# A change to a kernel

A Trainium2 kernel in Tile for eight cores. Each change is traced through the code before it is run; then its result is given, and at the end why.

## The inputs

From the reference program:

~~~python
kernel_name = 'mk_seq_postln_d1_jaxref_r2_bc0283'
_drawn_inputs = setup_float32
def setup_float32(seed: int=0):
    np.random.seed(seed)
    _w = jnp.asarray
    def _L0_attn_setup():
        import jax, jax.numpy as jnp
        import numpy as np
        import math
        HIDDEN = 512
        N_HEADS = 16
        HEAD = HIDDEN // N_HEADS
        key = jax.random.key(0)
        k1, k2, k3 = jax.random.split(key, 3)
        encodings = jax.random.normal(k1, (2, 1024, HIDDEN), dtype=jnp.float32)
        W_attn = jax.random.normal(k2, (HIDDEN, 3 * HIDDEN), dtype=jnp.float32) * 0.02
        b_attn = jnp.zeros((3 * HIDDEN,), dtype=jnp.float32)
        W_out = jax.random.normal(k3, (HIDDEN, HIDDEN), dtype=jnp.float32) * 0.02
        b_out = jnp.zeros((HIDDEN,), dtype=jnp.float32)
        return {'encodings': encodings, 'W_attn': W_attn, 'b_attn': b_attn, 'W_out': W_out, 'b_out': b_out}
    _L0_attn_in = _L0_attn_setup()
    def _L0_ffn_setup():
        import jax, jax.numpy as jnp
        import numpy as np
        CAPACITY_FACTOR = 0.5
        key = jax.random.key(0)
        ks = jax.random.split(key, 5)
        B, S, D, F = (4, 2048, 512, 2048)
        scale_in = 1.0 / np.sqrt(D)
        scale_ff = 1.0 / np.sqrt(F)
        return {'hidden_states': jax.random.normal(ks[0], (B, S, D), dtype=jnp.float32), 'w_router': jax.random.normal(ks[1], (D,), dtype=jnp.float32) * scale_in, 'W1': jax.random.normal(ks[2], (D, F), dtype=jnp.float32) * scale_in, 'b1': jnp.zeros((F,), dtype=jnp.float32), 'W2': jax.random.normal(ks[3], (F, D), dtype=jnp.float32) * scale_ff, 'b2': jnp.zeros((D,), dtype=jnp.float32)}
    _L0_ffn_in = _L0_ffn_setup()
    _d = {'L0_attn_encodings': _L0_attn_in['encodings'], 'L0_attn_W_attn': _L0_attn_in['W_attn'], 'L0_attn_b_attn': _L0_attn_in['b_attn'], 'L0_attn_W_out': _L0_attn_in['W_out'], 'L0_attn_b_out': _L0_attn_in['b_out'], 'L0_ffn_w_router': _L0_ffn_in['w_router'], 'L0_ffn_W1': _L0_ffn_in['W1'], 'L0_ffn_b1': _L0_ffn_in['b1'], 'L0_ffn_W2': _L0_ffn_in['W2'], 'L0_ffn_b2': _L0_ffn_in['b2']}
    _x0 = _d['L0_attn_encodings']
    _d['L0_attn_encodings'] = jax.random.normal(jax.random.fold_in(jax.random.key(0), 1), (8, 1024, 512), dtype=_x0.dtype)
    del _x0
    return _d
def setup_float32(seed=0):
    import zlib
    import numpy as np
    out = dict(_drawn_inputs(seed))
    spreads = {'L0_attn_b_attn': (0.0, 0.1),
     'L0_attn_b_out': (0.0, 0.1),
     'L0_ffn_b1': (0.0, 0.513),
     'L0_ffn_b2': (0.0, 0.358)}
    factors = {'L0_attn_W_attn': 2.955}
    for name, (base, spread) in spreads.items():
        noise = np.random.default_rng([zlib.crc32(name.encode()), seed]).standard_normal(out[name].shape)
        drawn = base * np.exp(spread * noise) if base else spread * noise
        out[name] = jnp.asarray(drawn.astype(out[name].dtype))
    for name, factor in factors.items():
        out[name] = (out[name] * factor).astype(out[name].dtype)
    return out
def setup_inputs():
    return {k: jnp.asarray(v).astype(jnp.bfloat16) for k, v in setup_float32(0).items()}
~~~

## The kernel

This version passes the check below. Parts that the changes do not touch are left out, as marked.

~~~python
import math
from collections import deque
from contextlib import ExitStack
from concourse import bass, mybir
from concourse.libnrt import CoreAddress, get_dma_mask_from_physical, logical_to_physical_core_id
BF = mybir.dt.bfloat16
F32 = mybir.dt.float32
F16 = mybir.dt.float16
I32 = mybir.dt.int32
U32 = mybir.dt.uint32
AF = mybir.ActivationFunctionType
ALU = mybir.AluOpType
AX = mybir.AxisListType
ENG = mybir.EngineType
P = 128
B, S, D, F = 8, 1024, 512, 2048
H, HD = 16, 32
KD = D // P
NT = S // P
CW = 256
NCH = S // CW
FT = F // P
KSEL = S // 2
NW = KSEL // P
NE = 6
SURE = KSEL - (NT - NE) * P
EPS = 1e-5
NEAR = 5
DENSE = 6
WIN = {1: [(0, 64), (64, 192), (192, 320), (320, 448)], 2: [(448, 576), (576, 704)],
       3: [(704, 832), (832, 960), (960, 1024)]}
XR = D + 2
def input_shard_spec():
    return {"L0_attn_encodings": (("core_a", "core_b", "hbm"), None, None)}
def route(arm):
    r = arm.logical % 8
    root = logical_to_physical_core_id(arm.logical - r, arm.node_id_4)
    to = CoreAddress.from_physical(root)
    return r, dict(pid=to.pnc, routing_id=to.rid,
                   dma_engine_mask=get_dma_mask_from_physical(arm.pa.phys, root))
def arrivals(arm, ranks):
    root = logical_to_physical_core_id(arm.logical, arm.node_id_4)
    return sum(get_dma_mask_from_physical(
        logical_to_physical_core_id(arm.logical + r, arm.node_id_4), root).bit_count() for r in ranks)
def kernel(tc, ins, outs):
# ... lines 46 to 54 left out
    fin = {w: nc.dram_tensor(f"fin{w}", [S, D], BF) for w in WIN}
    bas = nc.dram_tensor("bas", [S, D], BF)
    x1d = nc.dram_tensor("x1d", [S, D], BF)
    es = ExitStack()
    cst = es.enter_context(tc.sbuf_pool(name="cst", bufs=1))
    wrk = es.enter_context(tc.sbuf_pool(name="wrk", bufs=2))
    psS = es.enter_context(tc.psum_pool(name="psS", bufs=3))
    psA = es.enter_context(tc.psum_pool(name="psA", bufs=1))
    psF = es.enter_context(tc.psum_pool(name="psF", bufs=1))
    es_att = ExitStack()
    att = es_att.enter_context(tc.sbuf_pool(name="att", bufs=1))
    es_ep = ExitStack()
    ep = es_ep.enter_context(tc.sbuf_pool(name="ep", bufs=12))
    def sc(name, shape, dt):
        return cst.tile(shape, dt, name=name)
    def sa(name, shape, dt):
        return att.tile(shape, dt, name=name)
# ... lines 72 to 78 left out
    QK = sa("QK", [P, 2, KD, S], BF)
    V = sa("V", [P, NT, H, HD + 1], BF)
# ... lines 81 to 85 left out
    def load_wa(n0):
        nc.sync.dma_start(out=Wa[:, :, n0:n0 + CW], in_=wav[:, :, n0:n0 + CW])
# ... lines 88 to 119 left out
    bhl = sc("bhl", [P, 2, D], BF)
    ones = sc("ones", [P, P], BF)
    nc.vector.memset(ones[:], 1.0)
    nc.vector.memset(V[:, :, :, HD:HD + 1], 1.0)
    iof = wrk.tile([P, KSEL], F32, name="iof", tag="xr")
    nc.gpsimd.iota(iof[:], pattern=[[1, KSEL]], base=0, channel_multiplier=0,
                   allow_small_or_imprecise_dtypes=True)
    ioh = sc("ioh", [P, KSEL], F16)
    nc.vector.tensor_scalar(ioh[:], iof[:], -1024.0, None, ALU.add)
# ... lines 129 to 134 left out
    nc.gpsimd.iota(pidx[:, :, 0], pattern=[[1, NT]], base=0, channel_multiplier=0,
                   allow_small_or_imprecise_dtypes=True)
    nc.gpsimd.iota(pidx[:, :, 1], pattern=[[0, NT]], base=0, channel_multiplier=1,
                   allow_small_or_imprecise_dtypes=True)
    nc.vector.tensor_copy(pay[:, :, 0:2], pidx[:])
    nwsum = sc("nwsum", [P, 1], F32)
# ... lines 141 to 146 left out
    R = sc("R", [P, NT, H], F32)
    s_col = sc("s_col", [P, NT], F32)
    C = sc("C", [P, NT, CW], BF)
    cnt = sc("cnt", [P, NT], F32)
    rank = sc("rank", [P, NT], F32)
    PM = sc("PM", [P, NT, KSEL], BF)
# ... lines 153 to 156 left out
    info = {}
    for w in range(NW):
        info[w] = (sc(f"gate{w}", [P, 1], F32), sc(f"idx{w}", [P, 1], I32), sc(f"xs{w}", [P, D], BF),
                   sc(f"xsT{w}", [P, KD, P], BF))
    turn = [0, True]
    def bank(shape, dt, name):
        turn[0] ^= 1
        if turn[0] and turn[1]:
            return psA.tile(shape, dt, name=name, tag="a")
        return psF.tile(shape, dt, name=name, tag="f")
    def load_xT(t):
        pt = bank([P, 2, KD, P], BF, "ptx")
        for i in range(2):
            for d in range(KD):
                nc.tensor.transpose(pt[:, i, d, :], xn[:, t + i, d * P:(d + 1) * P], idb[:])
        for i in range(2):
            nc.vector.tensor_copy(xT[:, :, (t + i) * P:(t + i + 1) * P], pt[:, i, :, :])
    def qk_mm(ps, g, c0):
        for which in range(2):
            for d in range(KD):
                nc.tensor.matmul(ps[:, which * CW:(which + 1) * CW],
                                 Wa[:, d, which * D + g * P: which * D + (g + 1) * P],
                                 xT[:, d, c0:c0 + CW], start=(d == 0), stop=(d == KD - 1))
    def qk_out(ps, g, c0):
        nc.vector.tensor_tensor(QK[:, :, g, c0:c0 + CW], ps.rearrange("p (w c) -> p w c", w=2),
                                bT[:, g:g + 5:4].unsqueeze(2).to_broadcast([P, 2, CW]), ALU.add)
    def qk(g, j):
        ps = bank([P, 512], F32, "psqm")
        qk_mm(ps[:], g, j * CW)
        qk_out(ps[:], g, j * CW)
    def v_mm(ps, t):
        for d in range(KD):
            nc.tensor.matmul(ps, xT[:, d, t * P:(t + 1) * P], Wa[:, d, 2 * D:3 * D],
                             start=(d == 0), stop=(d == KD - 1))
    def vproj(t):
        ps = bank([P, 512], F32, "psv")
        v_mm(ps[:], t)
        nc.vector.tensor_copy(V[:, t, :, 0:HD], ps[:].rearrange("p (h e) -> p h e", h=H))
    scale = 1.0 / math.sqrt(HD)
    E = {}
    def score_unit(j, g, u):
        c0 = j * CW
        diag = u == j
        st = [psS.tile([P, 2, 512], F32, name=f"ps{a}", tag="s") for a in range(2)]
        for kk in range(2):
            kt = 2 * u + kk
            q0 = P if (diag and kk) else 0
            w = CW - q0
            for h in range(4):
                hs = slice(HD * h, HD * (h + 1))
                nc.tensor.matmul(st[h // 2][:, h % 2, kk * CW: kk * CW + w],
                                 QK[hs, 1, g, kt * P:(kt + 1) * P], QK[hs, 0, g, c0 + q0:c0 + CW],
                                 start=True, stop=True)
        n = 384 if diag else 512
        for a in range(2):
            e = ep.tile([P, 2, 512], BF, name="e", tag="e")
# ... lines 213 to 218 left out
    AV = {}
    def av_group(j, g, part=None):
# ... lines 221 to 226 left out
        for i, (u, kk, qi, h) in enumerate(todo):
            if part is not None and (part == 1) != (u == us[-1]):
                continue
            off = CW if (u == j and kk == 1) else kk * CW + qi * P
            nc.tensor.matmul(av[:, qi, h, :], E[j, g, u, h // 2][:, h % 2, off:off + P],
                             V[:, 2 * u + kk, 4 * g + h, :], start=(i == 0),
                             stop=(i == len(todo) - 1), skip_group_check=True)
        if part == 0:
            return
# ... lines 236 to 240 left out
    on, OT, rs, mv, sr = {}, {}, {}, {}, {}
    def o_transpose(j, g0=0, g1=KD):
        pt = bank([P, g1 - g0, 2, P], BF, "pto")
        for g in range(g0, g1):
            for qi in range(2):
                nc.tensor.transpose(pt[:, g - g0, qi, :], on[j][:, qi, g * P:(g + 1) * P], idb[:])
        nc.vector.tensor_copy(OT[j][:, g0:g1, :].rearrange("p g c -> p (g c)"),
                              pt[:].rearrange("p g q c -> p (g q c)"))
    xrs = {}
    def resid(j):
        for t in (2 * j, 2 * j + 1):
            xrs[t] = wrk.tile([P, D], F32, name="xr", tag="xr")
            nc.gpsimd.tensor_tensor(xrs[t][:], xn[:, t, :], bias[:], ALU.add)
    def out_proj(j, qi):
        if qi == 0:
            mv[j] = wrk.tile([P, 2, 2], F32, name="mv", tag="mv")
        t = 2 * j + qi
        ps = bank([P, 512], F32, "pso")
        xr = xrs[t]
        for g in range(KD):
            nc.tensor.matmul(ps[:], OT[j][:, g, qi * P:(qi + 1) * P], Wo[:, g, :],
                             start=(g == 0), stop=(g == KD - 1))
        r = wrk.tile([P, D], F32, name="r", tag="r", bufs=4)
        rs[j, qi] = r[:]
        nc.vector.tensor_tensor(r[:], ps[:], xr[:], ALU.add)
    def stats(j, qi):
        st = wrk.tile([P, 6], F32, name="st", tag="st")
        nc.vector.bn_stats(st[:], rs[j, qi])
        nc.vector.bn_aggr(mv[j][:, qi, :], st[:])
    def res_begin(ps, t):
        nc.tensor.matmul(ps, idb[:], xn[:, t, :], start=True, stop=False)
        for i in range(2):
            nc.tensor.matmul(ps, e0[:], bhl[:, i, :], start=False, stop=False)
    looks = []
    def res_end(j, qi, ps, other_bank=()):
        for g in range(KD):
            i = nc.tensor.matmul(ps, OT[j][:, g, qi * P:(qi + 1) * P], Wo[:, g, :],
                                 start=False, stop=(g == KD - 1))
            for o in other_bank:
                tc.declare_no_dep(i.ins, o.ins, reason="another bank")
        rs[j, qi] = ps
    def res_stats(j, *qis):
        if j not in mv:
            mv[j] = wrk.tile([P, 2, 2], F32, name="mv", tag="mv")
        for qi in qis:
            st = wrk.tile([P, 6], F32, name="st", tag="st")
            looks.append(nc.vector.bn_stats(st[:], rs[j, qi]))
            nc.vector.bn_aggr(mv[j][:, qi, :], st[:])
    def raw_mm(j, ps):
        for qi in range(2):
            t = 2 * j + qi
            for g in range(KD):
                nc.tensor.matmul(ps[:, qi, 0:3], OT[j][:, g, qi * P:(qi + 1) * P], wow3[:, g, :],
                                 start=(g == 0), stop=(g == KD - 1))
            for d in range(KD):
                nc.tensor.matmul(ps[:, qi, 3:4], xT[:, d, t * P:(t + 1) * P], bTb[:, 28 + d:29 + d],
                                 start=(d == 0), stop=(d == KD - 1))
    def raw_out(j, ps):
        if j not in sr:
            sr[j] = wrk.tile([P, 2], F32, name="sr", tag="sr")
        nc.vector.reduce_sum(sr[j][:], ps[:], axis=AX.X)
    def raw_scores(j):
        ps = bank([P, 2, 4], F32, "pss")
        raw_mm(j, ps)
        raw_out(j, ps)
    last = {}
    def last_rows():
        for qi in range(2):
            res_begin(last["r"][:, qi, :], NT - 2 + qi)
        for qi in range(2):
            res_end(NCH - 1, qi, last["r"][:, qi, :])
        raw_mm(NCH - 1, last["s"])
    def keep(t0, t1, src):
        for t in range(t0, t1):
            for w in WIN:
                a, b = max(t * P, WIN[w][0][0]) - t * P, min(t * P + P, WIN[w][-1][1]) - t * P
                if a < b:
                    nc.sync.dma_start(out=fin[w][t * P + a:t * P + b, :], in_=src[a:b, t - t0, :])
        for to in (bas[:, :], out[0]):
            own.append(nc.sync.dma_start(out=to[t0 * P:t1 * P, :].rearrange("(t p) d -> p t d", p=P),
                                         in_=src[:, 0:t1 - t0, :]))
    own = []
    x1r = x1d[:, :].rearrange("(t p) d -> p t d", p=P)
    rstd_, nb_ = {}, {}
    def norm_a(j):
        mean, var = mv[j][:, :, 0], mv[j][:, :, 1]
        t1 = wrk.tile([P, 2], F32, name="t1", tag="t1")
        rstd_[j] = wrk.tile([P, 2], F32, name="rstd", tag="rstd")
        nb_[j] = wrk.tile([P, 2], F32, name="nb", tag="nb")
        nc.vector.tensor_scalar(t1[:], var, EPS, None, ALU.add)
        nc.gpsimd.tensor_tensor(rstd_[j][:], t1[:], mhalf[:], ALU.pow)
        nc.vector.scalar_tensor_tensor(nb_[j][:], mean, nwsum[:], sr[j][:], ALU.mult, ALU.add)
    def norm_s(j):
        nc.vector.scalar_tensor_tensor(s_col[:, 2 * j:2 * j + 2], nb_[j][:], cb[:], rstd_[j][:], ALU.add, ALU.mult)
    def norm_b(j, act):
        mean, var, rstd = mv[j][:, :, 0], mv[j][:, :, 1], rstd_[j]
        a = wrk.tile([P, 2], F32, name="a", tag="a")
        t2 = wrk.tile([P, 2], F32, name="t2", tag="t2")
        nm = wrk.tile([P, 2], F32, name="nm", tag="nm")
        nb1 = wrk.tile([P, 2], F32, name="nb1", tag="nb1")
        nb2 = wrk.tile([P, 2], F32, name="nb2", tag="nb2")
        base = wrk.tile([P, 2, D], BF, name="base", tag="base")
        if act:
            nc.gpsimd.tensor_scalar(nm[:], mean, -1.0, None, ALU.mult)
            nc.gpsimd.tensor_tensor(nb1[:], nm[:], rstd[:], ALU.mult)
            for qi in range(2):
                nc.scalar.activation(x1b[:, 2 * j + qi, :], rs[j, qi], AF.Identity,
                                     bias=nb1[:, qi:qi + 1], scale=rstd[:, qi:qi + 1])
        else:
            for qi in range(2):
                nc.vector.tensor_scalar(x1b[:, 2 * j + qi, :], rs[j, qi], mean[:, qi:qi + 1],
# ... lines 352 to 360 left out
        for qi in range(2):
            if act:
                nc.scalar.activation(base[:, qi, :], rs[j, qi], AF.Identity,
                                     bias=nb2[:, qi:qi + 1], scale=a[:, qi:qi + 1])
            else:
                nc.gpsimd.tensor_scalar(base[:, qi, :], rs[j, qi], a[:, qi:qi + 1], nb2[:, qi:qi + 1],
                                        ALU.mult, ALU.add)
        keep(2 * j, 2 * j + 2, base)
    def compare(j):
        pr = bank([P, 2, P], F32, "psr")
        for qi in range(2):
            nc.tensor.transpose(pr[:, qi, :], s_col[:, 2 * j + qi:2 * j + qi + 1].to_broadcast([P, P]), idf[:])
        if j < NCH - 1:
            s2 = wrk.tile([P, 2, P], F32, name="s2", tag="s2")
            nc.vector.tensor_copy(s2[:], pr[:])
            pr = s2
        ahead[j] = pr
# ... lines 378 to 382 left out
        def both(u):
            nc.vector.tensor_scalar(C[:, u, :], prf, s_col[:, u:u + 1], None, ALU.is_le, ALU.add,
                                    accum_out=cnt[:, u:u + 1])
        def first():
            nc.vector.tensor_scalar(C[:, a, P:], pr[:, 1, :], s_col[:, a:a + 1], None, ALU.is_le, ALU.add,
                                    accum_out=cnt[:, a:a + 1])
        def own_tile(i, u):
            dd = C[:, u, i * P:(i + 1) * P]
            nc.vector.scalar_tensor_tensor(dd, pr[:, i, :], s_col[:, u:u + 1], tri[:], ALU.is_le, ALU.mult)
            nc.vector.scalar_tensor_tensor(dd, pr[:, i, :], s_col[:, u:u + 1], dd, ALU.is_lt, ALU.max)
# ... lines 393 to 395 left out
    def ranks(j):
        a, b = 2 * j, 2 * j + 1
        rp = bank([P, 2], F32, "rp")
        for i in range(2):
            us = [a + k for k in range(i + 1)] + list(range(a))
            for n, u in enumerate(us):
                nc.tensor.matmul(rp[:, i:i + 1], C[:, u, i * P:(i + 1) * P], ones[:, 0:1],
                                 start=(n == 0), stop=(n == len(us) - 1))
        if a:
            nc.vector.scalar_tensor_tensor(rank[:, 0:a], rank[:, 0:a], float(2 * P), cnt[:, 0:a],
# ... lines 406 to 408 left out
    def setup_a():
        pb = bank([P, 512], F32, "psb")
        for g in range(KD):
            nc.tensor.matmul(pb[:], bTb[:, 8 + g:9 + g].to_broadcast([P, P]), Wo[:, g, :],
                             start=(g == 0), stop=(g == KD - 1))
        nc.vector.tensor_tensor(bias[:], pb[:], bob[:], ALU.add)
    def setup_b():
        nc.vector.tensor_copy(bhl[:, 0, :], bias[:])
        nc.vector.tensor_tensor(bhl[:, 1, :], bias[:], bhl[:, 0, :], ALU.subtract)
    junk = sc("junk", [P, D], BF)
    def setup_c():
        nc.vector.reduce_sum(nwsum[:], wrb[:], axis=AX.X)
        nc.vector.tensor_scalar(nwsum[:], nwsum[:], -1.0, None, ALU.mult)
        nc.vector.scalar_tensor_tensor(junk[:], bias[:], 1.0, wrb[:], ALU.mult, ALU.mult, accum_out=cb[:])
    def setup_w(g):
        nc.vector.scalar_tensor_tensor(junk[:], Wo[:, g, :], 1.0, wrb[:], ALU.mult, ALU.mult,
                                       accum_out=wow[:, g:g + 1])
    def setup_z():
        for i in range(3):
            nc.vector.tensor_copy(wow3[:, :, i], wow[:])
            if i < 2:
                nc.vector.tensor_tensor(wow[:], wow[:], wow3[:, :, i], ALU.subtract)
    def gates(t0, t1):
        nc.scalar.activation(gt[:, t0:t1], s_col[:, t0:t1], AF.Tanh, scale=0.5)
    def pays(t0, t1):
        g = gt[:, t0:t1]
        nc.vector.tensor_scalar(g, g, 0.25, 0.25, ALU.mult, ALU.add)
        nc.vector.tensor_copy(pay[:, t0:t1, 2], g)
        nc.vector.tensor_tensor(pay[:, t0:t1, 3], g, pay[:, t0:t1, 2], ALU.subtract)
    def places(sel, n):
        pp_ = bank([P, NT], F32, "pp_")
        nc.tensor.matmul(pp_[:, 0:n], tri[:], sel[:, 0:n], start=True, stop=False)
        for t in range(n - 1):
            nc.tensor.matmul(pp_[:, t + 1:n], ones[:], sel[:, t:t + 1].to_broadcast([P, n - 1 - t]),
                             start=False, stop=(t == n - 2))
        nc.vector.scalar_tensor_tensor(place[:, 0:n], sel[:, 0:n], -1024.0, pp_[:, 0:n], ALU.mult, ALU.add)
    def certain():
        nc.vector.tensor_scalar(selr[:, 0:NE], rank[:, 0:NE], float(SURE), None, ALU.is_lt)
        places(selr, NE)
        nc.vector.tensor_scalar(selc[:, 0:NE], place[:, 0:NE], P - 1024.0, None, ALU.is_lt)
    def others():
        nc.vector.scalar_tensor_tensor(selr[:], rank[:], float(KSEL), selc[:], ALU.is_lt, ALU.subtract)
        places(selr, NT)
    def onehot(w, t0, t1):
        a = max(w - 1, 0) * P
        nc.vector.tensor_tensor(PM[:, t0:t1, w * P:(w + 1) * P],
                                ioh[:, a:a + P].unsqueeze(1).to_broadcast([P, t1 - t0, P]),
                                place[:, t0:t1].unsqueeze(2).to_broadcast([P, t1 - t0, P]), ALU.is_equal)
    def fetch(w):
        n = NT if w else NE
        gate, idx, xs, xsT = info[w]
        pp = bank([P, 4], F32, "pp")
        for t in range(n):
            nc.tensor.matmul(pp[:], PM[:, t, w * P:(w + 1) * P], pay[:, t, :], start=(t == 0), stop=(t == n - 1))
        pl = wrk.tile([P, 4], F32, name="pl", tag="pl")
        nc.vector.tensor_copy(pl[:], pp[:])
        nc.vector.scalar_tensor_tensor(pl[:, 0:1], pl[:, 0:1], float(P), pl[:, 1:2], ALU.mult, ALU.add)
        nc.vector.tensor_scalar(idx[:], pl[:, 0:1], float(S - 1), None, ALU.min)
        if w == NW - 1:
            nc.vector.tensor_scalar(last_at[:], pl[:, 0:1], -1024.0 - WIN[w][0][0], None, ALU.add)
        nc.gpsimd.indirect_dma_start(
            out=xs[:], out_offset=None, in_=x1d[:, :],
            in_offset=bass.IndirectOffsetOnAxis(ap=idx[:].bitcast(U32), axis=0))
        nc.vector.tensor_tensor(gate[:], pl[:, 2:3], pl[:, 3:4], ALU.add)
    def gather_T(w, pts, mid=None):
        n = NT if w else NE
        for d in range(KD):
            pt = pts[d * len(pts) // KD]
            for t in range(n):
                if mid and d == 0 and t == n // 2:
                    mid()
                nc.tensor.matmul(pt[:, d % (KD // len(pts)), :], x1b[:, t, d * P:(d + 1) * P],
                                 PM[:, t, w * P:(w + 1) * P], start=(t == 0), stop=(t == n - 1))
        m = KD // len(pts)
        for k, pt in enumerate(pts):
            nc.vector.tensor_copy(info[w][3][:, k * m:(k + 1) * m, :], pt)
    def gather_half(k):
        pt = bank([P, 2, P], F32, "ptg")
        for d in range(2):
            for t in range(NE):
                nc.tensor.matmul(pt[:, d, :], x1b[:, t, (2 * k + d) * P:(2 * k + d + 1) * P], PM[:, t, 0:P],
                                 start=(t == 0), stop=(t == NE - 1))
        nc.vector.tensor_copy(info[0][3][:, 2 * k:2 * k + 2, :], pt[:])
    def rows_T(w):
        gate, idx, xs, xsT = info[w]
        pt = bank([P, KD, P], BF, "ptg")
        for d in range(KD):
            nc.tensor.transpose(pt[:, d, :], xs[:, d * P:(d + 1) * P], idb[:])
        nc.vector.tensor_copy(xsT[:], pt[:])
# ... lines 498 to 501 left out
    qoff = sc("qoff", [P, NT], F32)
    nc.gpsimd.iota(qoff[:], pattern=[[P, NT]], base=0, channel_multiplier=0, allow_small_or_imprecise_dtypes=True)
    def guard_a():
        cl = wrk.tile([P, NT * H], F32, name="cl", tag="cl", bufs=1)
        rf = R[:].rearrange("p t h -> p (t h)")
        nc.vector.tensor_scalar(cl[:], rf, 1e-25, 1e25, ALU.max, ALU.min)
        nc.vector.scalar_tensor_tensor(cl[:], rf, 1.0, cl[:], ALU.mult, ALU.is_equal, accum_out=okn[:])
    def guard_b():
        pf = bank([1, 1], F32, "pf")
        nc.tensor.matmul(pf[:], okn[:], ones[:, 0:1], start=True, stop=True)
        nc.vector.tensor_copy(flag[:], pf[:])
    def guard():
        v = nc.values_load(flag[:], min_val=0, max_val=P * NT * H)
        with tc.If(v < P * NT * H, preferred_fallthrough_block=False):
            with tc.sbuf_pool(name="fb", bufs=1) as fb:
                exact(fb)
    def early():
        return [lambda: (gates(0, NE), certain()), lambda: onehot(0, 0, NE),
                lambda: (pays(0, NE), gather_T(0, [bank([P, KD, P], F32, "ptg")[:]])), lambda: fetch(0)]
    def exact(fb):
        onf = fb.tile([P, NT, D], BF, name="onf")
        base = fb.tile([P, NT, D], BF, name="basef")
        kpos = fb.tile([P, S], F32, name="kpos")
        nc.gpsimd.iota(kpos[:], pattern=[[1, S]], base=0, channel_multiplier=-1,
                       allow_small_or_imprecise_dtypes=True)
        mk = fb.tile([P, S], F32, name="mkf")
        qm = fb.tile([P, 4, P], BF, name="qm")
        nc.vector.memset(qm[:], 0.0)
        sm = fb.tile([P, S], F32, name="sm")
        ng = fb.tile([P, S], F32, name="ng")
        em = fb.tile([P, S], BF, name="em")
        eT = fb.tile([P, NT, P], BF, name="eT")
        oT = fb.tile([P, KD, P], BF, name="oTf")
        c1 = fb.tile([P, 8], F32, name="c1")
        st = fb.tile([P, 6], F32, name="stf")
        with tc.For_i(0, NT, 1) as t:
            td = bass.ds(t, 1)
            with tc.For_i(0, KD, 1) as g:
# ... lines 540 to 542 left out
                with tc.For_i(0, 4, 1) as h:
                    ps = psS.tile([P, 2, 512], F32, name="psx", tag="s")
                    for k in range(2):
                        nc.tensor.matmul(ps[:, k, :], qm[:, bass.ds(h, 1), :],
                                         QK[:, 1, bass.ds(g, 1), k * 512:(k + 1) * 512], start=True, stop=True)
                    nc.vector.tensor_scalar(mk[:], kpos[:], qoff[:, td], None, ALU.is_le)
                    nc.vector.tensor_tensor(sm[:], ps[:].rearrange("p a c -> p (a c)"), mk[:], ALU.mult)
# ... lines 550 to 554 left out
                    pt = psF.tile([P, NT, P], BF, name="ptx2", tag="f")
# ... lines 556 to 558 left out
                    av = psF.tile([P, HD + 1], F32, name="avx", tag="f")
# ... lines 560 to 565 left out
            pt = psF.tile([P, KD, P], BF, name="ptx3", tag="f")
# ... lines 567 to 569 left out
            ps = psF.tile([P, D], F32, name="psx3", tag="f")
# ... lines 571 to 588 left out
        ps = psS.tile([P, NT, P], F32, name="psx4", tag="s")
# ... lines 590 to 600 left out
        for step in early():
            step()
        nc.vector.tensor_copy(on[NCH - 1][:], onf[:, NT - 2:NT, :])
        o_transpose(NCH - 1)
        last_rows()
        raw_mm(NCH - 1, last["s"])
        res_stats(NCH - 1, 0)
    units = [(j, g, u) for j in range(NCH) for g in range(KD) for u in [j] + list(range(j))]
    with es, tc.manual_schedule(engines={ENG.PE, ENG.DVE, ENG.Activation}):
        wp = psF.tile([P, 512], F32, name="wp", tag="f")
        for _ in range(92):
            nc.tensor.matmul(wp[:, 0:40], warm[:, 0:P], warm[:, 0:40], start=True, stop=True)
        load_xT(0)
        ps0 = bank([P, 512], F32, "psqm")
        qk_mm(ps0[:], 0, 0)
        pt = psS.tile([P, 32], BF, name="ptb", tag="s")
# ... lines 617 to 620 left out
        for j in range(NCH):
            on[j] = att.tile([P, 2, D], BF, name="on", tag="on", bufs=NCH)
            OT[j] = att.tile([P, KD, CW], BF, name="OT", tag="OT", bufs=NCH)
        L = NCH - 1
# ... lines 625 to 637 left out
        F2 = {
            3: [lambda: av_group(0, 0), lambda: setup_w(0)], 4: [lambda: av_group(0, 1), lambda: setup_w(1)],
            5: [lambda: av_group(0, 2), lambda: setup_w(2)], 6: [lambda: av_group(0, 3), lambda: setup_w(3)],
            7: [lambda: av_group(1, 0)], 8: [setup_z], 11: [lambda: o_transpose(0)], 13: [lambda: resid(0)],
            14: [lambda: o_transpose(1)], 15: [lambda: stats(0, 0)], 16: [setup_c], 17: [lambda: stats(0, 1), lambda: norm_a(0)],
            18: [lambda: resid(1), lambda: norm_s(0), lambda: norm_b(0, False)], 19: [setup_b], 20: [lambda: stats(1, 0)], 21: [lambda: compare_b(0, 0, 2)],
            22: [lambda: compare_b(0, 2), lambda: stats(1, 1)], 23: [lambda: norm_a(1)],
            24: [lambda: resid(2), lambda: norm_s(1), lambda: norm_b(1, False)], 25: [lambda: o_transpose(2)], 26: [lambda: compare_b(1, 0, 2)],
            27: [lambda: stats(2, 0), lambda: compare_b(1, 2)], 28: [lambda: stats(2, 1), lambda: norm_a(2)],
            29: [lambda: norm_s(2), lambda: norm_b(2, False)], 30: [lambda: compare_b(2, 0, 4)], 31: [lambda: compare_b(2, 4)],
            32: [lambda: o_transpose(L, 0, 1)], 33: [lambda: ranks(2), lambda: gates(0, NE), certain], 34: [lambda: pays(0, NE)],
        }
        qk(1, 0)
        score_unit(*units[0])
        qk(2, 0)
        score_unit(*units[1])
        qk(3, 0)
        load_xT(2)
        score_unit(*units[2])
        qk(0, 1)
        score_unit(*units[3])
        vproj(0)
        vproj(1)
        for n in range(3, len(units)):
            j, g, u = units[n]
            if n + 1 < len(units):
                score_unit(*units[n + 1])
            if n + 1 == len(units):
                last["r"] = psS.tile([P, 2, 512], F32, name="pso3", tag="s")
                av_group(j, g, 0)
                res_begin(last["r"][:, 0, :], NT - 2)
            for step in F1.get(n, []):
                step()
            if n > 7 and u == j:
                av_group(*units[n - 1][:2])
            for step in F2.get(n, []):
                step()
        av_group(L, KD - 1, 1)
        res_begin(last["r"][:, 1, :], NT - 1)
        turn[1] = False
        last["s"] = psA.tile([P, 2, 4], F32, name="pss3", tag="a")
        o_transpose(L, 3, 4)
        guard_a()
        res_end(L, 0, last["r"][:, 0, :])
        guard_b()
        res_stats(L, 0)
        res_end(L, 1, last["r"][:, 1, :], looks)
        raw_mm(L, last["s"])
        es_ep.close()
        guard()
        es_att.close()
        ffn = es.enter_context(tc.sbuf_pool(name="ffn", bufs=2))
        hT = {0: ffn.tile([P, FT, P], BF, name="hT", tag="hT")}
        for to in (warm[0:1, 0:1], hT[0][0:1, 0, 0:1]):
            nc.scalar.activation(to, mhalf[0:1, 0:1], AF.Gelu_apprx_tanh)
        res_stats(L, 1)
        raw_out(L, last["s"])
        norm_a(L)
        norm_s(L)
        def up(w, q, mid=None):
            if q == 0 and w:
                hT[w] = ffn.tile([P, FT, P], BF, name="hT", tag="hT")
            xsT, hp = info[w][3], psS.tile([P, 2, 512], F32, name="hp", tag="s")[:, 0, :]
            for ff in range(4):
                f = q * 4 + ff
                if mid and ff == 3:
                    mid()
                for d in range(KD):
                    nc.tensor.matmul(hp[:, ff * P:(ff + 1) * P], W1[:, d, f * P:(f + 1) * P], xsT[:, d, :],
                                     start=(d == 0), stop=(d == KD - 1))
            for ff in range(4):
                f = q * 4 + ff
                nc.scalar.activation(hT[w][:, f, :], hp[:, ff * P:(ff + 1) * P], AF.Gelu_apprx_tanh,
                                     bias=bT[:, 12 + f:13 + f])
        yps, yx = {}, {}
        def down(w, q0, q1):
            if w not in yps:
                yps[w] = [psA.tile([P, 512], F32, name="yp", tag="a")]
            for f in range(int(q0 * 4), int(q1 * 4)):
                nc.tensor.matmul(yps[w][0][:], hT[w][:, f, :], W2[:, f, :], start=(f == 0), stop=(f == FT - 1))
        def down_halves(w):
            yps[w] = [psA.tile([P, D // 2], F32, name="yp", tag="a"), psF.tile([P, D // 2], F32, name="yph", tag="f")]
            for k, yp in enumerate(yps[w]):
                for f in range(FT):
                    nc.tensor.matmul(yp[:], hT[w][:, f, :], W2[:, f, k * D // 2:(k + 1) * D // 2],
                                     start=(f == 0), stop=(f == FT - 1))
        lnv = {}
        def finish(w):
            finish_a(w)
            finish_b(w)
        xbs = {}
        def finish_x(w):
            gate, idx, xs, xsT = info[w]
            xbs[w] = ffn.tile([P, D], F32, name="xb", tag="xb")
            nc.vector.scalar_tensor_tensor(xbs[w][:], b2b[:], gate[:], xs[:], ALU.mult, ALU.add)
        def finish_a(w):
            gate, idx, xs, xsT = info[w]
            yx[w] = ffn.tile([P, XR], BF, name="yb", tag="yb")
            nc.vector.tensor_copy(yx[w][:, D:D + 2].bitcast(I32), idx[:])
            if w not in xbs:
                finish_x(w)
            xb = xbs[w]
            u_ = ffn.tile([P, D], F32, name="u_", tag="u_")
            n = len(yps[w])
            st = ffn.tile([P, n, 6], F32, name="st2", tag=f"st{n}")
            mv2 = ffn.tile([P, 2], F32, name="mv2", tag="mv2")
            for k, yp in enumerate(yps[w]):
                c = slice(k * D // n, (k + 1) * D // n)
                nc.vector.scalar_tensor_tensor(u_[:, c], yp[:], gate[:], xb[:, c], ALU.mult, ALU.add)
                nc.vector.bn_stats(st[:, k, :], u_[:, c])
            nc.vector.bn_aggr(mv2[:], st[:])
            t1 = ffn.tile([P, 1], F32, name="t12", tag="t12")
            lnv[w] = u_, mv2, t1
            if w == NW - 1:
                nc.scalar.activation(t1[:], mv2[:, 1:2], AF.Sqrt, bias=epsq[:])
                nc.vector.reciprocal(t1[:], t1[:])
                return
            nc.vector.tensor_scalar(t1[:], mv2[:, 1:2], EPS / 4, None, ALU.add)
            nc.gpsimd.tensor_tensor(t1[:], t1[:], mhalf[:, 0:1], ALU.pow)
        def finish_b(w):
            gate, idx, xs, xsT = info[w]
            u_, mv2, t1 = lnv[w]
            yb = yx[w]
            nc.vector.tensor_scalar(yb[:, 0:D], u_[:], mv2[:, 0:1], t1[:], ALU.subtract, ALU.mult)
            if w == NW - 1:
                merge_b(yb)
            for arm in tc.SwitchCoreId([ENG.Pool, ENG.SP], n=128):
                r, to = route(arm)
                if w == 1 and r in far:
                    cc.remote_dma(landF[:, r - NEAR], marks[:], remote_sem=sem["f"], **to)
                if r in near:
                    cc.remote_dma(landN[w][:, r - 1], yb[:], remote_sem=sem["n", w, r if w == NW - 1 else 0], **to)
                elif r in far:
                    if w == NW - 1:
                        if r not in dense:
                            cc.remote_dma(landN[w][:, r - 1], yb[:], remote_sem=sem["n", w, r], **to)
                            continue
                        for k, (a, b) in enumerate(WIN[w]):
                            cc.remote_dma(land[w][k][:, r - DENSE], merged[0:b - a, k, :], remote_sem=sem[w, k], **to)
                    for v in range(max(w, 1), NW if w < NW - 1 else 0):
                        nc.gpsimd.indirect_dma_start(
                            out=fin[v][:, :], out_offset=bass.IndirectOffsetOnAxis(ap=idx[:].bitcast(U32), axis=0),
                            in_=yb[:, 0:D], in_offset=None)
                        if v > w or w == 0:
                            continue
                        for k, (a, b) in enumerate(WIN[w]):
                            cc.remote_dma(land[w][k][:, r - NEAR], fin[w][a:b, :], remote_sem=sem[w, 0], **to)
                    if w > 1:
                        cc.remote_dma(landT[w][:, r - of(w)[0]], yb[:], remote_sem=sem[w, "t"], **to)
                    if w == NW - 2:
                        for k, (a, b) in enumerate(WIN[NW - 1]):
                            if r in dense:
                                nc.sync.dma_start(out=stay[0:b - a, k, :], in_=fin[NW - 1][a:b, :])
                            else:
                                cc.remote_dma(landM[k][:, r - NEAR], fin[NW - 1][a:b, :], remote_sem=sem["m", 0], **to)
                else:
                    for v, ks in puts_of[w]:
                        if ks == [0]:
                            put(arm, 0, yb)
                        else:
                            near_put(arm, v, ks)
                    if w == 1:
                        cc.wait_inc(sem["f"], arrivals(arm, far), acquire=[landF[:]])
                    if w > 1:
                        cc.wait_inc(sem[w, "t"], arrivals(arm, of(w)), acquire=[landT[w][:]])
                    if w:
                        windows(arm, w, of(w), land[w], w)
                    if w == NW - 2:
                        windows(arm, NW - 1, range(NEAR, DENSE), landM, "m")
        def windows(arm, w, ranks, lands, key):
            if key != NW - 1:
                cc.wait_inc(sem[key, 0], len(lands) * arrivals(arm, ranks), acquire=[t[:] for t in lands])
            for k, (a, b) in enumerate(WIN[w]):
                if key == NW - 1:
                    cc.wait_inc(sem[key, k], arrivals(arm, ranks), acquire=[lands[k][:]])
                store(arm, ranks, out[ranks[0]:ranks[-1] + 1, a:b, :].rearrange("b p d -> p b d"), lands[k][:])
        def near_put(arm, w, ks):
            for k in ks:
                if w == NW - 1:
                    cc.wait_inc(sem["n", w, k], arrivals(arm, [k]), acquire=[landN[w][:, k - 1]])
                elif k == near[0]:
                    cc.wait_inc(sem["n", w, 0], arrivals(arm, near), acquire=[landN[w][:]])
                put(arm, k, landN[w][:, k - 1])
        NL = len(WIN[NW - 1])
        WL = [b - a for a, b in WIN[NW - 1]]
        LO = [sum(WL[:k]) for k in range(NL + 1)]
        hit = ffn.tile([P, LO[NL] + P], BF, name="hit", bufs=1)
        free = ffn.tile([P, NL], F32, name="free", bufs=1)
        diag = ffn.tile([P, NL, P], BF, name="diag", bufs=1)
        stay = ffn.tile([P, NL, D], BF, name="stay", bufs=1)
        merged = ffn.tile([P, NL, D], BF, name="merged", bufs=1)
        pm = []
        def merge_hits():
            nc.vector.tensor_scalar(hit[:, 0:LO[NL]], ioh[:, 0:LO[NL]], last_at[:], None, ALU.is_equal)
        def merge_free():
            pc = psF.tile([P, NL], F32, name="pc", tag="f")
            for k in range(NL):
                nc.tensor.matmul(pc[:, k:k + 1], hit[:, LO[k]:LO[k] + P], ones[:, 0:1], start=True, stop=True)
            nc.vector.tensor_scalar(free[:], pc[:], -1.0, 1.0, ALU.mult, ALU.add)
            for k in range(NL):
                nc.vector.tensor_scalar(diag[:, k, :], idb[:], free[:, k:k + 1], None, ALU.mult)
        def merge_a():
            wp = psS.tile([P, 2, 512], F32, name="wp", tag="s")
            for _ in range(6):
                nc.tensor.matmul(wp[:, 1, :], warm[:, 0:P], warm[:], start=True, stop=True)
            for k, n in enumerate(WL):
                pm.append(psS.tile([P, 2, 512], F32, name="pm", tag="s"))
                for h in range(2):
                    nc.tensor.matmul(pm[k][0:n, h, 0:D // 2], diag[0:n, k, 0:n], stay[0:n, k, h * D // 2:(h + 1) * D // 2],
                                     start=True, stop=False)
        def merge_b(yb):
            for k, n in enumerate(WL):
                for h in range(2):
                    nc.tensor.matmul(pm[k][0:n, h, 0:D // 2], hit[:, LO[k]:LO[k + 1]], yb[:, h * D // 2:(h + 1) * D // 2],
                                     start=False, stop=True)
                nc.vector.tensor_copy(merged[0:n, k, 0:D // 2], pm[k][0:n, 0, 0:D // 2])
                nc.scalar.activation(merged[0:n, k, D // 2:D], pm[k][0:n, 1, 0:D // 2], AF.Copy)
        puts, stores = {}, {}
        near, far, dense = range(1, NEAR), range(NEAR, B), range(DENSE, B)
        def of(w):
            return dense if w == NW - 1 else far
        rows = deque((w, k) for w in range(NW) for k in (range(1, DENSE) if w == NW - 1 else near))
        puts_of = {}
        for w, early, after in ((0, 0, 0), (1, 4, 3), (2, 1, 4), (3, 0, DENSE - 1)):
            puts_of[w] = ([(v, [k]) for v, k in [rows.popleft() for _ in range(early)]] + [(w, [0])]
                          + [(v, [k]) for v, k in [rows.popleft() for _ in range(after)]])
        def store(arm, ranks, to, row):
            i = nc.sync.dma_start(out=to, in_=row)
            for o in puts.get(arm.logical, []):
                tc.declare_no_dep(i.ins, o.ins, reason="rows of other ranks")
            stores.setdefault(arm.logical, []).append((ranks, i))
        def put(arm, r, row):
            i = nc.gpsimd.indirect_dma_start(
                out=out[:, :, :].rearrange("b s d -> (b s) d"), element_offset=r * S * D,
                out_offset=bass.IndirectOffsetOnAxis(ap=row[:, D:D + 2].bitcast(U32), axis=0),
                in_=row[:, 0:D], in_offset=None)
            mine = puts.setdefault(arm.logical, [])
            for o in mine + (own if r else []) + [st for ranks, st in stores[arm.logical] if r not in ranks]:
                tc.declare_no_dep(i.ins, o.ins, reason="other rows")
            mine.append(i)
        def ship(ks):
            for arm in tc.SwitchCoreId([ENG.Pool, ENG.SP], n=128):
                r, to = route(arm)
                if r == 0 and ks[0] == 0:
                    cc.wait_entry_barrier(synchronizes=[landB[0][:]])
                for k in ks:
                    if r in near:
                        cc.remote_dma(landB[k][:, r - 1], bas[k * CW:(k + 1) * CW, :].rearrange("(t p) d -> p t d", p=P),
                                      remote_sem=sem["b", k], **to)
        def take(ks):
            for arm in tc.SwitchCoreId([ENG.Pool, ENG.SP], n=128):
                r, to = route(arm)
                for k in ks:
                    if r == 0:
                        cc.wait_inc(sem["b", k], arrivals(arm, near), acquire=[landB[k][:]])
                        for i in near:
                            store(arm, [i], out[i, k * CW:(k + 1) * CW, :].rearrange("(t p) d -> p t d", p=P),
                                  landB[k][:, i - 1])
        def mark():
            for k, w in enumerate(landT):
                nc.vector.tensor_scalar(marks[:, k, :], info[w][1][:].to_broadcast([P, 2]),
                                        float(WIN[w][0][0]), None, ALU.is_lt)
        def count_late():
            mk = ffn.tile([P, NW, B - NEAR], F32, name="mk", bufs=1)
            m1 = ffn.tile([P, 1], BF, name="m1", bufs=1)
            nc.vector.memset(mk[:], 0.0)
            for k, w in enumerate(landT):
                nc.vector.tensor_copy(mk[:, w, 0:len(of(w))], landF[:, of(w)[0] - NEAR:, k, 0])
            with nc.allow_low_precision("a count of at most 24"):
                nc.vector.reduce_sum(m1[:], mk[:].rearrange("p i b -> p (i b)"), axis=AX.X)
            return m1
        def sum_late(m1):
            pf = psS.tile([1, 1], F32, name="pl8", tag="s")
            nc.tensor.matmul(pf[:], m1[:], ones[:, 0:1], start=True, stop=True)
            nc.vector.tensor_copy(late[:], pf[:])
        def late_rows():
            v = nc.values_load(late[:], min_val=0, max_val=P * (B - NEAR) * NW)
            with tc.If(v > 0, preferred_fallthrough_block=False):
                for i in landT:
                    for r in of(i):
                        row = landT[i][:, r - of(i)[0], :]
                        ix = ffn.tile([P, 1], I32, name="ix", tag="ix")
                        nc.vector.tensor_scalar(ix[:], row[:, D:D + 2].bitcast(I32), r * S, None, ALU.add)
                        nc.gpsimd.indirect_dma_start(
                            out=out[:, :, :].rearrange("b s d -> (b s) d"),
                            out_offset=bass.IndirectOffsetOnAxis(ap=ix[:].bitcast(U32), axis=0),
                            in_=row[:, 0:D], in_offset=None)
        landM = [ffn.tile([b - a, DENSE - NEAR, D], BF, name=f"landM{k}", bufs=1) for k, (a, b) in enumerate(WIN[NW - 1])]
        land = {w: [ffn.tile([b - a, len(of(w)), D], BF, name=f"land{w}{k}", bufs=1)
                    for k, (a, b) in enumerate(WIN[w])] for w in WIN}
        landT = {w: ffn.tile([P, len(of(w)), XR], BF, name=f"landT{w}", bufs=1) for w in range(2, NW)}
        landN = {w: ffn.tile([P, (DENSE if w == NW - 1 else NEAR) - 1, XR], BF, name=f"landN{w}", bufs=1)
                 for w in range(NW)}
        landB = [ffn.tile([P, NEAR - 1, 2, D], BF, name=f"landB{k}", bufs=1) for k in range(NCH)]
        late = ffn.tile([1, 1], I32, name="late", bufs=1)
        marks = ffn.tile([P, len(landT), 2], BF, name="marks", bufs=1)
        landF = ffn.tile([P, B - NEAR, len(landT), 2], BF, name="landF", bufs=1)
        nc.vector.memset(landF[:], 0.0)
        def blank():
            nc.vector.memset(stay[:], 0.0)
            nc.vector.memset(hit[:], 0.0)
        shared = [t[:] for w in land for t in land[w]] + [t[:] for t in [*landT.values(), *landN.values(), *landB, *landM, landF]]
        keys = ([(w, k) for w in WIN for k in range(len(WIN[w]) if w == NW - 1 else 1)] + [(w, "t") for w in landT] + [("b", k) for k in range(NCH)]
                + [("n", w, 0) for w in range(NW - 1)] + [("n", NW - 1, r) for r in range(1, DENSE)]
                + [("m", 0), "f"])
        with tc.collective(replica_groups=groups, shared_outs=shared, sems=len(keys)) as cc:
            sem = dict(zip(keys, cc.sems))
            up(0, 0)
            up(0, 1, lambda: compare(L))
            compare_b(L)
            down(0, 0, 0.25)
            up(0, 2)
            norm_b(L, True)
            up(0, 3)
            gates(NE, NT)
            down(0, 0.25, 1.75)
            ranks(L)
            down(0, 1.75, 2.25)
            others()
            down(0, 2.25, 3.25)
            ship([0, 3])
            take([0, 3, 1, 2])
            onehot(1, 0, 4)
            onehot(1, 4, NT)
            onehot(2, 0, NT)
            gather_T(1, [psF.tile([P, 2, P], F32, name="ptg", tag="f")[:],
                         psS.tile([P, 2, 512], F32, name="ptg1", tag="s")[:, 0, 0:2 * P].rearrange("p (d c) -> p d c", c=P)],
                     lambda: down(0, 3.25, 3.5))
            pays(NE, NT)
            finish_x(0)
            down(0, 3.5, 4)
            up(1, 0)
            fetch(1)
            onehot(3, 0, NT)
            up(1, 1)
            fetch(2)
            ship([1, 2])
            up(1, 2)
            finish_a(0)
            up(1, 3)
            finish_b(0)
            down(1, 0, 2)
            fetch(3)
            mark()
            down(1, 2, 3)
            rows_T(2)
            blank()
            down(1, 3, 4)
            up(2, 0)
            finish(1)
            for q in range(1, 4):
                up(2, q)
            rows_T(3)
            merge_hits()
            down(2, 0, 4)
            up(3, 0)
            finish(2)
            up(3, 1)
            merge_free()
            up(3, 2)
            m1 = count_late()
            up(3, 3)
            nc.scalar.activation(warm[0:1, 0:1], epsq[0:1, :], AF.Sqrt)
            down_halves(3)
            sum_late(m1)
            finish_a(3)
            merge_a()
            finish_b(3)
        late_rows()
~~~

## The check

Each version is built for the chip and then run in the instruction-level simulator with its race detector on. The run must end, and the outputs must be finite and agree with the reference within bounds. A version can fail by a data race, a semaphore race, a deadlock, NaN or inf, wrong values, a read of memory that it has not written, or a refusal by the build. The simulator fills memory that was never written with NaN and refuses most reads of bytes that still belong to an earlier tile. Tile gives a tile its slot at its first write; tiles of one tag take their slots in the order in which the code first writes them, while other ready work may be reordered; a deadlock over slots is found when the kernel is built.

## Change 1, to the kernel above

~~~diff
--- before.py
+++ after.py
@@ -783,7 +783,7 @@
                         for k, (a, b) in enumerate(WIN[w]):
                             cc.remote_dma(land[w][k][:, r - NEAR], fin[w][a:b, :], remote_sem=sem[w, 0], **to)
                     if w > 1:
-                        cc.remote_dma(landT[w][:, r - of(w)[0]], yb[:], remote_sem=sem[w, "t"], **to)
+                        cc.remote_dma(landT[w][:, r - of(w)[0]], yb[:], remote_sem=sem["t"], **to)
                     if w == NW - 2:
                         for k, (a, b) in enumerate(WIN[NW - 1]):
                             if r in dense:
@@ -798,8 +798,8 @@
                             near_put(arm, v, ks)
                     if w == 1:
                         cc.wait_inc(sem["f"], arrivals(arm, far), acquire=[landF[:]])
-                    if w > 1:
-                        cc.wait_inc(sem[w, "t"], arrivals(arm, of(w)), acquire=[landT[w][:]])
+                    if w == NW - 1:
+                        cc.wait_inc(sem["t"], sum(arrivals(arm, of(v)) for v in landT), acquire=[t[:] for t in landT.values()])
                     if w:
                         windows(arm, w, of(w), land[w], w)
                     if w == NW - 2:
@@ -827,13 +827,15 @@
         stay = ffn.tile([P, NL, D], BF, name="stay", bufs=1)
         merged = ffn.tile([P, NL, D], BF, name="merged", bufs=1)
         pm = []
+        counts = []
         def merge_hits():
             nc.vector.tensor_scalar(hit[:, 0:LO[NL]], ioh[:, 0:LO[NL]], last_at[:], None, ALU.is_equal)
         def merge_free():
-            pc = psF.tile([P, NL], F32, name="pc", tag="f")
+            pc = psF.tile([P, NL + 1], F32, name="pc", tag="f")
+            counts.append(pc)
             for k in range(NL):
                 nc.tensor.matmul(pc[:, k:k + 1], hit[:, LO[k]:LO[k] + P], ones[:, 0:1], start=True, stop=True)
-            nc.vector.tensor_scalar(free[:], pc[:], -1.0, 1.0, ALU.mult, ALU.add)
+            nc.vector.tensor_scalar(free[:], pc[:, 0:NL], -1.0, 1.0, ALU.mult, ALU.add)
             for k in range(NL):
                 nc.vector.tensor_scalar(diag[:, k, :], idb[:], free[:, k:k + 1], None, ALU.mult)
         def merge_a():
@@ -883,13 +885,14 @@
                 for k in ks:
                     if r in near:
                         cc.remote_dma(landB[k][:, r - 1], bas[k * CW:(k + 1) * CW, :].rearrange("(t p) d -> p t d", p=P),
-                                      remote_sem=sem["b", k], **to)
+                                      remote_sem=sem["b", k // 2], **to)
         def take(ks):
             for arm in tc.SwitchCoreId([ENG.Pool, ENG.SP], n=128):
                 r, to = route(arm)
                 for k in ks:
                     if r == 0:
-                        cc.wait_inc(sem["b", k], arrivals(arm, near), acquire=[landB[k][:]])
+                        if k in (0, 1):
+                            cc.wait_inc(sem["b", k], 2 * arrivals(arm, near), acquire=[landB[k][:], landB[3 - k][:]])
                         for i in near:
                             store(arm, [i], out[i, k * CW:(k + 1) * CW, :].rearrange("(t p) d -> p t d", p=P),
                                   landB[k][:, i - 1])
@@ -907,9 +910,9 @@
                 nc.vector.reduce_sum(m1[:], mk[:].rearrange("p i b -> p (i b)"), axis=AX.X)
             return m1
         def sum_late(m1):
-            pf = psS.tile([1, 1], F32, name="pl8", tag="s")
-            nc.tensor.matmul(pf[:], m1[:], ones[:, 0:1], start=True, stop=True)
-            nc.vector.tensor_copy(late[:], pf[:])
+            pf = counts[0][0:1, NL:NL + 1]
+            nc.tensor.matmul(pf, m1[:], ones[:, 0:1], start=True, stop=True)
+            nc.vector.tensor_copy(late[:], pf)
         def late_rows():
             v = nc.values_load(late[:], min_val=0, max_val=P * (B - NEAR) * NW)
             with tc.If(v > 0, preferred_fallthrough_block=False):
@@ -937,7 +940,7 @@
             nc.vector.memset(stay[:], 0.0)
             nc.vector.memset(hit[:], 0.0)
         shared = [t[:] for w in land for t in land[w]] + [t[:] for t in [*landT.values(), *landN.values(), *landB, *landM, landF]]
-        keys = ([(w, k) for w in WIN for k in range(len(WIN[w]) if w == NW - 1 else 1)] + [(w, "t") for w in landT] + [("b", k) for k in range(NCH)]
+        keys = ([(w, k) for w in WIN for k in range(len(WIN[w]) if w == NW - 1 else 1)] + ["t"] + [("b", k) for k in range(2)]
                 + [("n", w, 0) for w in range(NW - 1)] + [("n", NW - 1, r) for r in range(1, DENSE)]
                 + [("m", 0), "f"])
         with tc.collective(replica_groups=groups, shared_outs=shared, sems=len(keys)) as cc:
@@ -994,12 +997,12 @@
             finish(2)
             up(3, 1)
             merge_free()
+            m1 = count_late()
             up(3, 2)
-            m1 = count_late()
+            sum_late(m1)
             up(3, 3)
             nc.scalar.activation(warm[0:1, 0:1], epsq[0:1, :], AF.Sqrt)
             down_halves(3)
-            sum_late(m1)
             finish_a(3)
             merge_a()
             finish_b(3)
~~~

### Trace

1. The diff, hunk by hunk.
- `finish_b`, far branch: `landT[2]` and `landT[3]` are now sent under one semaphore, `sem["t"]`.
- `finish_b`, rank 0: the wait at each `w > 1` becomes one wait at `w == 3` for the sum, acquiring both `landT` tiles.
- `merge_free`: `pc` grows from `[P, 3]` to `[P, 4]` (psF tag "f") and is kept in `counts`; its read narrows to `pc[:, 0:NL]`.
- `ship`: chunk k is sent under `sem["b", k // 2]`.
- `take`: waits only at k 0 and 1, for twice the arrivals, acquiring `landB[k]` and `landB[3 - k]`.
- `sum_late`: the psS tile `pl8` goes; column 3 of `pc`, partition 0, is used.
- `keys`: one "t" and two "b" keys.
- Order at the tail: `count_late` before `up(3, 2)`, `sum_late` before `up(3, 3)`, and so before `down_halves(3)`.

2. `sem["t"]`: could the wait be met by a partial set? `landT` has keys 2 and 3. At w = 2, `of(2)` is `far` = 5, 6, 7, and each sends `landT[2][:, r - 5]`. At w = 3, rank 5 takes `continue` as it is not in `dense`; ranks 6 and 7 send `landT[3][:, r - 6]`. The amount is `arrivals(arm, far) + arrivals(arm, dense)`, which is exactly the five transfers. No proper subset of them reaches it. Only rank 0 reaches the `else` arm with the wait, since near is 1..4 and far 5..7. It is the only wait on that semaphore, so no lower threshold exists.

3. Who reads `landT[2]` between w = 2 and w = 3? The `windows` call at w = 2 uses `land[2]` under `sem[2, 0]`, and the one for `landM` uses `sem["m", 0]`. `landT` is read only in `late_rows`, after `finish_b(3)`. `for i in landT:` there follows the combined acquire. Could the later wait hang? Far ranks send in `finish_b(2)` and `finish_b(3)` and wait on nothing from rank 0 there, so the count arrives.

4. `keys`: are all names used still present? `sem["t"]` has the key "t"; `("b", 0)` and `("b", 1)` cover `k // 2` for k = 0..3 and `sem["b", k]` under `if k in (0, 1)`. Lookup closes, and `sems=len(keys)` follows the list.

5. The chunk semaphores, run by hand. Sender side, ranks 1 to 4:
- `ship([0, 3])`: chunk 0 goes to `landB[0]` under b,0 (0 // 2 = 0); chunk 3 goes to `landB[3]` under b,1 (3 // 2 = 1).
- `ship([1, 2])`: chunk 1 goes to `landB[1]` under b,0; chunk 2 goes to `landB[2]` under b,1.
So b,0 counts chunks {0, 1}, and b,1 counts chunks {2, 3}.

Receiver, `take([0, 3, 1, 2])` on rank 0, with A = `arrivals(arm, near)`:
- k = 0: waits b,0 for 2A, which is chunks 0 and 1 from all four senders; the acquire names `landB[0]` and `landB[3]`. Then four stores read `landB[0]`.
- k = 3: no wait, as 3 is not in (0, 1). Four stores read `landB[3][:, i - 1]`.
- k = 1: waits b,1 for 2A, chunks 2 and 3; the acquire names `landB[1]` and `landB[2]`. Stores read `landB[1]`.
- k = 2: no wait; stores read `landB[2]`.

6. Is 2A on b,0 at least a full count? Yes: 4 senders times two chunks, so nothing short of all of chunks 0 and 1 meets it. The threshold itself is not ambiguous. The pairing is the question: the acquire pairs {0, 3} and {1, 2}, while the increments pair {0, 1} and {2, 3}. For k = 1 and 2 the data is covered: chunk 1 by the earlier b,0 wait, chunk 2 by b,1. For k = 3 the stores of `landB[3]` are issued before the b,1 wait, and b,1 alone carries the completion of chunk 3.

7. Does anything else order the arrival of chunk 3 before that read? On the sender chunk 3 is issued before chunk 1, whose completion b,0 does count. That is issue order. The Trainium skill's DMA page states that DMAs on the same engine or queue are not ordered with each other and that the completion semaphore, at its full count, is the ordering the author has. The same page also says that a semaphore increment is a strongly ordered write that lands after every earlier write of that SDMA engine, so on silicon chunk 1's increments may well trail chunk 3's data if the same engines carry the same shares. The code declares no such edge: both transfers read different rows of `bas`, write different tiles, and nothing waits for chunk 3's arrival before chunk 1 goes out. The `acquire=[landB[k][:], landB[3 - k][:]]` asserts an order that the increments on b,0 do not provide; it lets the stores go without another wait. The remote writes into `landB[3]` and rank 0's reads of it stand unordered, which is a data race. This holds on every schedule.

8. Could the take block for ever, since rank 0 now waits for chunk 1 before storing chunk 0? `ship([1, 2])` does nothing but pass on rank 0, and ranks 1 to 4 issue their chunks with no wait on rank 0 after the entry barrier. The waits end.

9. PSUM: is `pc` still owned when `sum_late` writes column 3? psF has bufs=1 on tag "f". `merge_free` first writes `pc`; the next "f" tile is `yph` in `down_halves(3)`, which now follows `sum_late`. The `up` calls use psS only. So `pc` holds the slot until `nc.vector.tensor_copy(late[:], pf)` ends.

10. Does the new matmul with `start=True` in that bank spoil columns 0..2? It clears written bits, not data, over the quadrant, and the groups of columns 0..2 are each single and closed. The DVE read of `pc[:, 0:NL]` is issued earlier, and Tile serializes two engines in one bank of one tile. Column 3 is written at partition 0 only and read at `[0:1, 3:4]` only. Operands `m1` `[P, 1]` and `ones[:, 0:1]`, both BF, give a `[1, 1]` F32 output: legal.

11. `count_late` moved earlier: who writes `landF` before it? The memset, then the transfers acquired under `sem["f"]` in `finish_b(1)`, well before. `m1` is written before `sum_late` reads it. With `pl8` gone, psS has one tile fewer in its rotation, so `wp` and `pm` in `merge_a` meet no new holder.

12. Weighing. The "t" merge, the keys, the PSUM column and the moved steps close. The one fault is the mismatch between `k // 2` in `ship` and `3 - k` in `take`: `landB[3]` is stored to `out` on rank 0 with only b,0 waited, while its arrival is signalled on b,1. In time the data will probably have landed, so values may look right, but the race detector should find the remote write and the store's read unordered. A data race is forecast; the small doubt is whether the strong ordering of chunk 1's increments is credited as an order.

Verdict before the run: it fails with a data race (chance of passing: 7 in 100).

### Result

The version failed with a data race.

~~~text
concourse.bass_interp.WorkerRaceCondition: Worker process crashed during simulation: 1 (exit code 1)
Worker 1 raised bass_rust.RaceCondition: Multi-core race on landB3_2571: prior op issued by core 1, current op issued by core 0 (detected on core 0)
READ(landB3_2571) without proper synchronization with prior op WRITE(landB3_2571) that updates collective_7_88 to 16, but this READ only waited on collective_7_88 >= 0. The current op is SDMA packets on HWDGE queue of SP (qSPDynamicHW) engines 0,1,2,3,4,5,6,7,8,9,10,11,12,13,14,15 (#41 on engine 0).
Prior Instruction I-2750 :  PL RemoteDMAHostgenTriggerAnt wait:S[DMAHW1_88]>=112 out=[dt.bfloat16@landB3_2571_set:[[4096, 128], [1, 1024]]] in=[dt.bfloat16@bas_set+393216:[[512, 128], [65536, 2], [1, 512]]] local_sem_update=SyncUpdate(sync_type='semaphore', id=146, ant_name='DMAHOSTGEN2_88', update_mode='sem-add-imm', update_value=16, update_reg=None) dma_engine_masks=[65535] alu_ops=[0] n_srcs=[1] n_dsts=[1] dst_core_ids=[4] dst_routing_ids=[0] dst_write_sems=[108] dst_write_sem_names=['collective_7_88'] src_core_ids=[256] src_read_sems=[256] src_read_sem_names=['']  layer=timed_kernel
Current Instruction I-2896 :  SP DMACopy wait:S[DMAHW7_88]>=96 out=[dt.bfloat16@out_set+917504:[[512, 128], [65536, 2], [1, 512]]] in=[dt.bfloat16@landB3_2571_set:[[4096, 128], [512, 2], [1, 512]]] queue=qSPDynamicHW mode=Copy oob_is_err=True cce_op=AluOpType.bypass single_packet=False ant_dge_precooked=True  update:S[DMAHW7_88]+=16 layer=timed_kernel
Prior Instruction Traceback:
File "kernel.py", line 961, in kernel
ship([0, 3])
File "kernel.py", line 887, in ship
cc.remote_dma(landB[k][:, r - 1], bas[k * CW:(k + 1) * CW, :].rearrange("(t p) d -> p t d", p=P),
~~~

## Trying a fix

Step 6 found this: collective_7_88 is the eighth key, ("b", 1); core 1 writes `landB3_2571` under it, and core 0's store waited only for >= 0. The sending key must pair chunks as the acquire does; changing `ship` keeps both early waits.

~~~diff
--- before.py
+++ after.py
@@ -886,5 +886,5 @@
                     if r in near:
                         cc.remote_dma(landB[k][:, r - 1], bas[k * CW:(k + 1) * CW, :].rearrange("(t p) d -> p t d", p=P),
-                                      remote_sem=sem["b", k // 2], **to)
+                                      remote_sem=sem["b", min(k, 3 - k)], **to)
         def take(ks):
             for arm in tc.SwitchCoreId([ENG.Pool, ENG.SP], n=128):
~~~

Chunks 0 and 3 now count on key 0, chunks 1 and 2 on key 1. Each wait for twice `arrivals(arm, near)` therefore covers both tiles it acquires, and `take` reads each pair after its wait. Neither total nor key count changes, and no memory is added. The remaining risk is a second fault hidden behind the first, in the merged `sem["t"]` wait or the shared `pc` bank; both appear ordered, so a pass is likely. Chance of passing: 92 in 100.

The patched version passed the check.

The run confirms that pairing the keys as `take` acquires them ends the race, and that no second fault hid behind it; the patched version was not run on a chip. This cures the fault and also mends `landB[1]`, which had the same mismatch. It gives up no part of the change: two "b" keys stay, and chunk 0's stores still need a second chunk, now 3 instead of 1. Regrouping `take` would be the other place. The other hunks passed together, not alone.

## Why change 1 failed

The deciding rule is settled from the tools: `wait_inc` as called here only declares a count, and later accesses of the acquired buffers wait for it, so the acquire of `landB[3]` on b,0 counts nothing of chunk 3, whose remote writes increment b,1. Before the change each chunk had its own key, and each `landB[k]` was acquired on it.

Chunk 1 leaves after chunk 3, the mask 65535 covers all 16 engines, and b,0's full count includes chunk 1. By the ordering that step 7 quotes, chunk 3 has then likely landed (not run).

On a chip. Only the checker objects to this; by the code and the pages no harm to the result on a chip follows (not run).

The trace in hindsight. Steps 5 to 7 decided it. Steps 5, 6 and 8 are inexact where they let `wait_inc` itself wait: as called here it executes nothing, and the later accesses of the buffers it acquires wait. By the acquires alone, `landB[1]` had the same mismatch as `landB[3]`: it was signalled on b,0 and acquired on b,1. Step 6's closing of chunk 1 "by the earlier b,0 wait" rests on the SP queue having already waited there; the message does not test it. The doubt in step 12, whether strong ordering of chunk 1's increments is credited, is settled for the detector: it is not. The patched version keeps the merged `sem["t"]`, the two "b" keys, the fourth column of `pc` and the earlier `sum_late`, and passes, so steps 2 to 4 and 9 to 11 closed rightly in their outcome.

To carry over. When a change merges arrival semaphores, list for each buffer the semaphore that its sender increments and the one whose wait names it in `acquire=`; where they differ, something else must order the read after a wait that counts the buffer's own arrivals, even if each total is right. Matching groupings give that order directly to the reads that come later in the code than the wait that acquires their buffer.
